# A change to a kernel

A Trainium2 kernel in raw Bass. Each change is traced through the code before it is run; then its result is given, and at the end why.

## The inputs

The reference program's inputs, by name, type and shape:

~~~text
x: float32 [1, 2048, 256]
ctx_1024: float32 [1, 1601, 256]
mask_BxSxS2_ik0: int32 [1, 2048, 1601]
g_xattn: float32 [2]
g_ffn: float32 [2]
L0_xattn_wq: float32 [256, 256]
L0_xattn_bq: float32 [256]
L0_xattn_wk: float32 [256, 256]
L0_xattn_bk: float32 [256]
L0_xattn_wv: float32 [256, 256]
L0_xattn_bv: float32 [256]
L0_xattn_wo: float32 [256, 256]
L0_xattn_bo: float32 [256]
L0_ffn_w1s: float32 [256, 1024]
L0_ffn_w2s: float32 [256, 1024]
L0_ffn_w3s: float32 [1024, 256]
L0_ffn_W1: float32 [8, 256, 1024]
L0_ffn_W2: float32 [8, 256, 1024]
L0_ffn_W3: float32 [8, 1024, 256]
L0_ffn_Wg: float32 [256, 8]
L1_xattn_wq: float32 [256, 256]
L1_xattn_bq: float32 [256]
L1_xattn_wk: float32 [256, 256]
L1_xattn_bk: float32 [256]
L1_xattn_wv: float32 [256, 256]
L1_xattn_bv: float32 [256]
L1_xattn_wo: float32 [256, 256]
L1_xattn_bo: float32 [256]
L1_ffn_W_gate_router: float32 [256, 8]
L1_ffn_expert_bias: float32 [8]
L1_ffn_Wg: float32 [8, 256, 192]
L1_ffn_Wu: float32 [8, 256, 192]
L1_ffn_Wd: float32 [8, 192, 256]
L1_ffn_Wg_s: float32 [256, 192]
L1_ffn_Wu_s: float32 [256, 192]
L1_ffn_Wd_s: float32 [192, 256]
~~~

## The kernel

This version passes the check below. Parts that the changes do not touch are left out, as marked.

~~~python
from contextlib import ExitStack
# ... lines 2 to 7 stand in the diff
ACT = mybir.ActivationFunctionType
AX = mybir.AxisListType
P = 128
T = 2048
D = 256
S = 1601
H = 16
DK = D // H
DB = D // P
QT = T // P
KT = -(-S // P)
# ... lines 19 to 28 stand in the diff
E = 8
RING = 3
# ... lines 31 to 36 stand in the diff
            eng.wait_ge(sem, value)
    else:
        eng.wait_ge(sem, value)
        if apart:
            eng.nop(nofuse=True)
class Scope:
    used = []
    def __init__(self, nc, ctx, stage):
        self.nc, self.ctx, self.stage = nc, ctx, stage
    def sb(self, name, shape, dt):
        return self.ctx.enter_context(self.nc.sbuf_tensor(f"{self.stage}_{name}", shape, dt))
    def ps(self, name, shape, dt):
        return self.ctx.enter_context(self.nc.psum_tensor(f"{self.stage}_{name}", shape, dt))
    def sem(self, name):
        made = self.ctx.enter_context(self.nc.semaphore(f"{self.stage}_{name}"))
        Scope.used.append(made.num)
        return made
def clear_semaphores(nc):
# ... lines 55 to 62 left out
    with nc.Block() as block:
        @block.gpsimd
# ... lines 65 to 75 stand in the diff
            pool.memset(const["ident"][:, :], 0.0).then_inc(filled, 1)
            pool.memset(const["ident_bf"][:, :], 0.0).then_inc(filled, 1)
            for n, m in enumerate((const["ident"], const["ident_bf"])):
                pool.wait_ge(filled, n + 1)
                pool.affine_select(out=m[:, :], in_=m[:, :], compare_op=ALU.not_equal, fill=1.0, base=0,
                                   pattern=[[-1, P]], channel_multiplier=1).then_inc(made, 1)
            pool.memset(const["ones"][:, :], 1.0).then_inc(filled, 1)
            pool.memset(const["zeros"][:, :], 0.0).then_inc(made, 1)
            pool.memset(const["earlier"][:, :], 1.0).then_inc(filled, 1)
            pool.wait_ge(filled, 4)
            pool.affine_select(out=const["earlier"][:, :], in_=const["earlier"][:, :], compare_op=ALU.is_gt, fill=0.0,
                               base=0, pattern=[[1, P]], channel_multiplier=-1).then_inc(made, 1)
            pool.wait_ge(made, 4)
            for n in range(const["number"].shape[1]):
                pool.memset(const["number"][:, n:n + 1], float(n)).then_inc(made, 1)
        @block.sync
        def _(sp):
# ... lines 93 to 98 stand in the diff
            act.activation(const["gates"][:, :], raw[:, :], ACT.Tanh).then_inc(gated, 1)
def prepare_context(nc, io, const, scratch, mask_q, unseen, x_now, stats):
    with ExitStack() as ctx:
        sc = Scope(nc, ctx, "ctx")
        order = "kvqo"
        names = [f"L{l}_xattn_w{w}" for w in order for l in range(2)]
        NW, WR, LOADS, VR = len(names), 4, 4, 2
# ... lines 106 to 108 left out
        c_t = sc.sb("c_t", [P, DB, S], F32)
        wk_t = sc.sb("wk_t", [P, 2, DB, D], F32)
# ... lines 111 to 118 stand in the diff
        ones = sc.sb("ones", [P, 1], BF16)
        bank = [sc.ps(f"bank{n}", [P, CH], F32) for n in range(4)]
        w_in = [sc.sem(f"w_in_{w}") for w in order]
        b_in, bv_in = sc.sem("b_in"), sc.sem("bv_in")
        c_in = [sc.sem(f"c_in{n}") for n in range(LOADS)]
        turned, copied = sc.sem("turned"), sc.sem("copied")
        b_turned, b_copied = sc.sem("b_turned"), sc.sem("b_copied")
        c_turned, c_copied = sc.sem("c_turned"), sc.sem("c_copied")
        k_ready, k_copied = sc.sem("k_ready"), sc.sem("k_copied")
        v_ready, v_added = sc.sem("v_ready"), sc.sem("v_added")
        v_stored = [sc.sem(f"v_stored{n}") for n in range(VR)]
        split = sc.sem("split")
        x_in, counted = sc.sem("x_in"), sc.sem("counted")
        k_stored = [sc.sem(f"k_stored{b}") for b in range(DB)]
# ... lines 133 to 137 left out
        chunks = [(l, b, c) for l, b in units for c in range(len(PIECES))]
        per = -(-(KT - 1) // LOADS)
        @block.gpsimd
        def _(pool):
# ... lines 142 to 144 left out
            for t in range(1, QT):
                pool.wait_ge(made, t + 1)
                pool.wait_ge(merged, t)
                pool.tensor_tensor(tile_sum[:, :], tile_sum[:, :], mask_q[:, t], ALU.add).then_inc(merged, 1)
        @block.sync
        def _(sp):
            def load_mask(t):
                if t >= 2:
                    sp.wait_ge(made, t - 1)
                sp.dma_start(raw[:, t % 2], io["mask_BxSxS2_ik0"][0, t * P:(t + 1) * P, :]).then_inc(landed[t % 2], 16)
            def load_weights(first, end):
                for n in range(first, end):
                    if n >= WR:
                        sp.wait_ge(turned, n - WR + 1)
# ... lines 159 to 162 left out
            load_mask(1)
            for n, (l, b) in enumerate(units):
# ... lines 165 to 171 stand in the diff
                    sp.dma_start(x_now[:, :, :], io["x"][0].rearrange("(t p) d -> p t d", p=P)).then_inc(x_in, 16)
            for kt in range(KT):
                kn = keys_of(kt)
                sp.wait_ge(v_added, kt + 1)
                sp.dma_start(scratch["v"][:, kt * P:kt * P + kn, :].rearrange("l p d -> p l d"), v_out[0:kn, kt % VR])\
# ... lines 177 to 181 left out
            for b in range(DB):
                sp.wait_ge(k_stored[b], 16 * 2 * PART)
        @block.tensor
        def _(pe):
            def turn_weight(n):
# ... lines 187 to 193 left out
                last.then_inc(turned, 1)
            for kt in range(KT):
                load = min(kt // per, LOADS - 1)
                pe.wait_ge(c_in[load], 16 if load < LOADS - 1 else 32)
                if kt >= 2:
                    pe.wait_ge(c_copied, kt - 1)
                kn = keys_of(kt)
# ... lines 201 to 207 left out
                turn_weight(n)
            pe.wait_ge(copied, 4)
# ... lines 210 to 216 stand in the diff
                                     start=(db == 0), stop=(db == DB - 1))
                last.then_inc(k_ready, 1)
            for kt in range(KT):
                if kt >= 2:
                    pe.wait_ge(v_added, kt - 1)
                kn = keys_of(kt)
                for db in range(DB):
# ... lines 224 to 230 stand in the diff
            pe.wait_ge(b_copied, 1)
            pe.wait_ge(merged, QT)
            for kt in range(KT):
                kn = keys_of(kt)
                pe.matmul(unseen[0:kn, kt:kt + 1], tile_sum[:, kt * P:kt * P + kn], ones[:, :], start=True, stop=True)
        @block.scalar
        def _(act):
# ... lines 238 to 241 left out
            act.dma_start(c_nat[0:keys_of(KT - 1), KT - 1], io["ctx_1024"][0, (KT - 1) * P:S, :])\
                .then_inc(c_in[LOADS - 1], 16)
            for n, name in enumerate(["L0_xattn_bq", "L0_xattn_bk", "L1_xattn_bq", "L1_xattn_bk"]):
                act.dma_start(b_nat[DB * n:DB * n + DB, :], io[name].rearrange("(b p) -> b p", p=P)).then_inc(b_in, 16)
            for l in range(2):
                for dst, name in ((bv[:, l], f"L{l}_xattn_bv"), (const["bo"][:, l], f"L{l}_xattn_bo")):
                    act.dma_start(dst, io[name].rearrange("(a n) -> a n", a=1).broadcast_to([P, D])).then_inc(bv_in, 16)
            def copy_weight(n):
                w, l = divmod(n, 2)
                dst = (wk_t[:, l], wv_t[:, :, l], const["wq_t"][:, l], const["wo_t"][:, l])[w]
                act.wait_ge(turned, n + 1)
                act.activation(dst, bank[n % 2][:, :].rearrange("p (b d) -> p b d", b=DB), ACT.Copy).then_inc(copied, 1)
            act.wait_ge(b_turned, 1)
            act.activation(const["bqk"][:, :], unseen[:, 0:4 * DB], ACT.Copy).then_inc(b_copied, 1)
            for n in range(4):
                copy_weight(n)
            act.wait_ge(b_copied, 1)
            for n, (l, b, c) in enumerate(chunks):
# ... lines 260 to 268 stand in the diff
        def _(dve):
            def convert(t):
                dve.wait_ge(landed[t % 2], 16 * (t // 2 + 1))
                dve.tensor_scalar(mask_q[:, t], raw[:, t % 2], 0.0, NEG, ALU.is_equal, ALU.mult).then_inc(made, 1)
            for kt in range(KT):
                kn = keys_of(kt)
                dve.wait_ge(c_turned, kt + 1)
                dve.tensor_copy(c_t[:, :, kt * P:kt * P + kn],
                                bank[2 + kt % 2][:, 0:DB * P].rearrange("p (b k) -> p b k", b=DB)[:, :, 0:kn])\
                    .then_inc(c_copied, 1)
# ... lines 279 to 288 stand in the diff
                dve.wait_ge(v_ready, kt + 1)
                if kt >= VR:
                    dve.wait_ge(v_stored[kt % VR], 16 * (kt // VR))
                dve.tensor_tensor(v_out[0:kn, kt % VR].rearrange("p l d -> p (l d)"), bank[2 + kt % 2][0:kn, :],
                                  bv[0:kn].rearrange("p l d -> p (l d)"), ALU.add).then_inc(v_added, 1)
                if AHEAD * len(units) + kt < QT:
                    convert(AHEAD * len(units) + kt)
# ... lines 296 to 311 stand in the diff
        self.KT = -(-size // P)
        self.late = late
        self.maxima_at = maxima_at
        self.copy_at = late + 1
        self.sums_at = min(late + 2, self.KT - 1)
        assert sum(n for _, n in pieces) == size and self.KT % RING == 1
    def keys_of(self, kt):
        return min(P, self.S - kt * P)
    def slice(self, k0, size):
        return slice(k0, k0 + size) if isinstance(self.first, int) else bass.ds(self.first + k0, size)
# ... lines 322 to 339 left out
def find_window(dve, turned, choice, window, ends_turned, stepped):
    first, last, start, fits, room = (choice[:, n:n + 1] for n in range(5))
    dve.wait_ge(ends_turned, 1)
    dve.tensor_reduce(first, turned[:, 0], AX.X, ALU.min).then_inc(stepped, 1)
    dve.tensor_reduce(last, turned[:, 1], AX.X, ALU.max).then_inc(stepped, 1)
    dve.wait_ge(stepped, 2)
    dve.tensor_scalar(start, first, float(S - WINDOW), None, ALU.min).then_inc(stepped, 1)
# ... lines 347 to 353 left out
def prepare_mask(nc, const, keys, mask_all, mask_q, mask_k):
    with ExitStack() as ctx:
        sc = Scope(nc, ctx, f"mask{keys.KT}")
        KT = keys.KT
        FIRST = min(8, KT)
        turn = [sc.ps(f"turn{n}", [P, 2 * FIRST * P], BF16) for n in range(2)]
        cut, turned, copied = sc.sem("cut"), sc.sem("turned"), sc.sem("copied")
# ... lines 361 to 377 stand in the diff
                    kn = keys.keys_of(kt)
                    last = pe.transpose(turn[t % 2][0:kn, kt * P:(kt + 1) * P], mask_q[:, t, kt * P:kt * P + kn],
                                        const["ident_bf"][:, :])
                last.then_inc(turned, 1)
        @block.scalar
        def _(act):
            for t in range(QT):
                act.wait_ge(turned, t + 1)
                src = turn[t % 2][:, :].rearrange("p (k q) -> p k q", q=P)
                for p, a, b in runs:
                    act.activation(mask_k[0:p, a:b, t * P:(t + 1) * P], src[0:p, a:b], ACT.Copy).then_inc(copied, 1)
def normalise(nc, const, stage, x_in, stats, x_nt, x_n):
    with ExitStack() as ctx:
        sc = Scope(nc, ctx, stage)
# ... lines 392 to 395 left out
        bank = [sc.ps(f"bank{n}", [P, CH], F32) for n in range(4)]
        spread, stable, rooted, inverted = (sc.sem(n) for n in ("spread", "stable", "rooted", "inverted"))
        scaled, turned = sc.sem("scaled"), sc.sem("turned")
# ... lines 399 to 425 left out
        def _(pe):
            for n in range(QT // 2):
                if n >= 4:
                    pe.wait_ge(copied[n % 2], (n - 4) // 2 + 1)
                for t in (2 * n, 2 * n + 1):
                    pe.wait_ge(scaled, t + 1)
                    for b in range(DB):
                        last = pe.transpose(bank[n % 4][:, ((t % 2) * DB + b) * P:((t % 2) * DB + b + 1) * P],
                                            x_n[:, t, b * P:(b + 1) * P], const["ident"][:, :])
                last.then_inc(turned, 1)
def project_queries(nc, const, scratch, l, x_nt, unseen=None, window=None):
# ... lines 437 to 444 stand in the diff
        bias_ready, numbered, scored, stepped = (sc.sem(n) for n in ("bias_ready", "numbered", "scored", "stepped"))
        if unseen is not None:
# ... lines 447 to 449 left out
            turned = unseen[0:1, 2 * P:4 * P].rearrange("a (n p) -> a n p", p=P)
# ... lines 451 to 453 left out
        halves = [(b, c) for b in range(DB) for c in range(0, NC, 2)]
        scale = float(DK) ** -0.5
        @block.gpsimd
        def _(pool):
            if unseen is not None:
                pool.iota(key_int[:, :], pattern=[[P, KT]], base=0, channel_multiplier=1).then_inc(numbered, 1)
                pool.wait_ge(numbered, 1)
                pool.tensor_copy(key[:, :], key_int[:, :]).then_inc(numbered, 1)
        @block.tensor
# ... lines 463 to 469 stand in the diff
                last.then_inc(ready, 1)
            if unseen is not None:
# ... lines 472 to 476 left out
        def _(act):
            act.activation(bias[:, :], const["bqk"][:, 2 * l * DB:(2 * l + 1) * DB], ACT.Copy, scale=scale)\
                .then_inc(bias_ready, 1)
# ... lines 480 to 505 stand in the diff
    tail_rows = S - (KT - 1) * P
# ... lines 507 to 521 stand in the diff
        p_bank = [sc.ps(f"p_bank{n}", [P, CH], F32) for n in range(RING)]
        o_bank = sc.ps("o_bank", [P, CH], F32)
        stack_in = [sc.sem(f"stack_in{n}") for n in range(RING)]
        values_in = sc.sem("values_in")
# ... lines 526 to 536 stand in the diff
        pv_done = sc.sem("pv_done")
# ... lines 538 to 546 stand in the diff
        assert ENTRIES % RING == 0
        def entries(mx, tail, fresh):
            steps, n = [], 0
            for s in range(KT):
                now = list(range(cuts[s], cuts[s + 1])) if mx else []
                if fresh and s == keys.maxima_at[0]:
                    now.insert(keys.maxima_at[1] if mx else 0, "maxima")
                now += ["sums"] * (s == keys.sums_at and tail)
                steps.append([(what, n + k) for k, what in enumerate(now)])
                n += len(now)
            return steps, n
        def entries_before(i):
# ... lines 559 to 564 stand in the diff
            return p_bank[ring_of(i, n)]
        def iterations(eng, body):
            def once(i):
                body(i, i % RING, i < H, i >= 2, 1 <= i <= H)
# ... lines 569 to 579 left out
        def pv_step(i, slot, s, tail, fresh):
            if s <= LATE:
                return (i - 2, (slot - 2) % RING, KT - LATE + s - 1) if tail else None
            return (i - 1, (slot - 1) % RING, s - 1 - LATE) if fresh else None
        @block.sync
# ... lines 585 to 594 stand in the diff
                    sp.wait_ge(tail_zero, 1)
                sp.dma_start(values[0:keys_of(kt), kt], scratch["v"][l, keys.slice(kt * P, keys_of(kt)), :])\
# ... lines 597 to 607 stand in the diff
                    load(i + 1, (slot + 1) % RING)
            def loop_body(i, slot, mx, tail, fresh):
                body(i, slot, mx, tail, fresh)
# ... lines 611 to 619 left out
            for i in range(H - RING, H + 1):
                body(i, i % RING, True, True, True)
            sp.wait_ge(cleared, 16 * len(clears))
        @block.gpsimd
        def _(pool):
# ... lines 625 to 632 stand in the diff
            def body(i, slot, mx, tail, fresh):
                if mx:
                    if not isinstance(i, int) or i >= RING:
                        wait(pool, pv_done, (i - 2) * KT, apart=True)
                    pool.tensor_copy(v_st[:, slot, :, 0:DK], values[:, :, bass.ds(i * DK, DK)]).then_inc(v_ready, 1)
# ... lines 638 to 644 stand in the diff
                if what == "maxima":
                    wait(pe, max_ready, i)
                    last = pe.transpose(bank[0:QT, 0:P], row_max[:, (slot - 1) % RING, :], const["ident"][:, :])
                elif what == "sums":
                    wait(pe, o_copied, i - 1)
                    for b in range(NC):
# ... lines 651 to 673 stand in the diff
                if kt == 0:
                    wait(pe, v_ready, h + 1)
                    if not isinstance(h, int) or h >= 1:
                        wait(pe, o_copied, h)
                wait(pe, exp_done, h * (2 * KT) + (2 * kt + 2))
# ... lines 679 to 683 left out
            def body(i, slot, mx, tail, fresh):
                if mx:
                    wait(pe, stack_in[slot], (i - slot) * (16 * LOADS // RING) + 16 * LOADS)
# ... lines 687 to 713 stand in the diff
                        wait(act, pv_done, (i - 1) * KT)
                        if not isinstance(i, int) or i >= 3:
                            wait(act, entry_ready, entries_before(i - 1) + sums_at)
                        act.activation(o_sb[:, :], o_bank[:, :], ACT.Copy).then_inc(o_copied, 1)
                    if now:
                        h, hs, kt = now
                        kn = keys_of(kt)
                        if not isinstance(h, int) or KT * h + kt >= RING:
# ... lines 722 to 734 stand in the diff
                if masked:
                    dve.tensor_tensor_reduce(junk[:, ring_of(i, n), 0:kn], bank_of(i, n)[:, 0:kn],
                                             mask_q[:, t, k0:k0 + kn], 1.0, -3.0e38, ALU.add, ALU.max, dst)\
                        .then_inc(entry_done, 1)
                else:
                    dve.tensor_reduce(dst, bank_of(i, n)[:, 0:kn], AX.X, ALU.max).then_inc(entry_done, 1)
# ... lines 741 to 755 stand in the diff
                dve.reciprocal(inv_sum[:, slot], sums[:, :, :, DK]).then_inc(inverted, 1)
                wait(dve, inverted, i - 1, apart=True)
                out = attn[:, :, bass.ds((i - 2) * DK, DK)].rearrange("p (c b) d -> p b c d", b=NC)
                dve.tensor_tensor(out, sums[:, :, :, 0:DK], inv_sum[:, slot].unsqueeze(3).to_broadcast([P, NC, NC, DK]),
                                  ALU.mult).then_inc(entry_done, 1)
            def body(i, slot, mx, tail, fresh):
                listed, many = entries(mx, tail, fresh)
# ... lines 763 to 770 left out
                if mx:
                    wait(dve, entry_done, entries_before(i) + many)
                    dve.tensor_reduce(row_max[:, slot, :], piece_max[:, slot], AX.X, ALU.max).then_inc(max_ready, 1)
# ... lines 774 to 777 left out
def attend_masked(nc, const, scratch, everything, attn, row_max, mask_all, window):
# ... lines 779 to 781 left out
    with nc.If(fits == 1):
        enter_branch(nc)
        with ExitStack() as masks:
            keys = Keys(start, WINDOW, [(0, WINDOW)], 2, (0, 2))
            sm = Scope(nc, masks, "window")
            mask_q, mask_k = sm.sb("mask_q", [P, QT, keys.S], BF16), sm.sb("mask_k", [P, keys.KT, T], BF16)
            prepare_mask(nc, const, keys, mask_all, mask_q, mask_k)
# ... lines 789 to 799 stand in the diff
        sc = Scope(nc, ctx, f"out{l}")
        x_in = x_now if x_src is None else sc.sb("x_in", [P, QT, D], F32)
        a_t = sc.sb("a_t", [P, DB, T], F32)
# ... lines 803 to 807 left out
        marked, turned = sc.sem("marked"), sc.sem("turned")
        copied = sc.sem("copied")
        ready, with_bias, added, counted = sc.sem("ready"), sc.sem("with_bias"), sc.sem("added"), sc.sem("counted")
# ... lines 811 to 884 left out
def route_and_share(nc, io, const, scratch, m, x_nt, x_n, acc, place, weight, slot_expert, resident=None):
    l, F, FW, FT, NS, K = m.l, m.F, m.FW, m.FT, m.NS, m.K
    with ExitStack() as ctx:
        sc = Scope(nc, ctx, f"share{l}")
# ... lines 889 to 891 left out
        bias = sc.sb("bias", [P, E], F32)
# ... lines 893 to 898 left out
        sums = sc.sb("sums", [P, 2, QT, E], F32)
# ... lines 900 to 1003 left out
        def _(dve):
            step = [0]
# ... lines 1006 to 1040 left out
            def place_tokens():
# ... lines 1042 to 1045 left out
                while d < QT:
                    dst = sums[:, now]
# ... lines 1048 to 1055 left out
                while d < E:
                    dst = ends[:, k]
# ... lines 1058 to 1085 left out
def run_slots(nc, io, const, scratch, m, slot_expert):
# ... lines 1087 to 1089 left out
    with ExitStack() as ctx:
        sc = Scope(nc, ctx, f"slots{l}")
        w_up = sc.sb("w_up", [P, 2, 2, DB, F], F32)
        w_dn = sc.sb("w_dn", [FW, 2, FT, D], F32)
        rows = sc.sb("rows", [P, 2, D], F32)
# ... lines 1095 to 1292 left out
def run_resident_slots(nc, const, scratch, m, slot_expert, resident):
    l, F, FW, FT, NS = m.l, m.F, m.FW, m.FT, m.NS
    HEAD, GROUP = 5, 3
    with ExitStack() as ctx:
        sc = Scope(nc, ctx, f"slots{l}")
        rows = sc.sb("rows", [P, NS, D], F32)
# ... lines 1299 to 1437 left out
def collect(nc, const, scratch, m, acc, place, weight, x_now, stats, x_dst):
    l, K = m.l, m.K
    with ExitStack() as ctx:
        sc = Scope(nc, ctx, f"collect{l}")
        back = sc.sb("back", [P, K, QT, D], F32)
        summed, final, stored, counted = sc.sem("summed"), sc.sem("final"), sc.sem("stored"), sc.sem("counted")
# ... lines 1444 to 1455 left out
        def _(sp):
            if x_dst is not None:
                for n in range(4):
                    sp.wait_ge(final, 4 * (n + 1))
                    sp.dma_start(x_dst.rearrange("(t p) d -> p t d", p=P)[:, 4 * n:4 * n + 4],
                                 x_now[:, 4 * n:4 * n + 4]).then_inc(stored, 16)
                sp.wait_ge(stored, 64)
        @block.vector
        def _(dve):
            for t in range(QT):
                dve.wait_ge(gathered[t], 16 * K)
                for k in range(K):
                    if l == 0:
                        dve.tensor_tensor(acc[:, t], acc[:, t], back[:, k, t], ALU.add).then_inc(summed, 1)
                    else:
                        dve.scalar_tensor_tensor(out=acc[:, t], in0=back[:, k, t], scalar=weight[:, k, t:t + 1],
                                                 in1=acc[:, t], op0=ALU.mult, op1=ALU.add).then_inc(summed, 1)
                    dve.wait_ge(summed, K * t + k + 1)
                dve.scalar_tensor_tensor(out=x_now[:, t], in0=acc[:, t], scalar=const["gates"][:, 2 + l:3 + l],
                                         in1=x_now[:, t], op0=ALU.mult, op1=ALU.add).then_inc(final, 1)
                if x_dst is None:
                    dve.wait_ge(final, t + 1)
                    dve.bn_stats(stats[:, t], x_now[:, t]).then_inc(counted, 1)
# ... lines 1479 to 1486 stand in the diff
    }
    with ExitStack() as ctx:
        sc = Scope(nc, ctx, "keep")
        const = {
            "ident": sc.sb("ident", [P, P], F32), "ident_bf": sc.sb("ident_bf", [P, P], BF16),
            "number": sc.sb("number", [P, Moe(1).NS], F32),
            "ones": sc.sb("ones", [P, P], F32), "zeros": sc.sb("zeros", [P, D], F32),
# ... lines 1494 to 1497 left out
            "wq_t": sc.sb("wq_t", [P, 2, DB, D], F32), "wo_t": sc.sb("wo_t", [P, 2, DB, D], F32),
            "bqk": sc.sb("bqk", [P, 4 * DB], F32),
# ... lines 1500 to 1506 stand in the diff
                clear_semaphores(nc)
            with ExitStack() as part:
                layer = Scope(nc, part, f"keep_a{l}")
                mask_all = unseen = window = None
                if l == 0:
                    mask_all, window = layer.sb("mask_all", [P, QT, S], BF16), layer.sb("window", [1, 2], I32)
# ... lines 1513 to 1520 left out
                attn = layer.sb("attn", [P, QT, D], F32) if l else x_now
                row_max = layer.sb("row_max", [P, RING, QT], F32)
# ... lines 1523 to 1552 left out
def kernel(**inputs):
# ... lines 1554 to 1558 left out
    arrays, io = {}, {}
    for name in _INS:
        a = _np.ascontiguousarray(inputs[name])
        arrays[f"in_{name}_dram"] = a
        io[name] = nc.dram_tensor(f"in_{name}_dram", a.shape, _mybir.dt.from_np(a.dtype), kind="ExternalInput").ap()
# ... lines 1564 to 1568 left out
~~~

## The check

Each version is built for the chip and then run in the instruction-level simulator with its race detector on. The run must end, and the outputs must be finite and agree with the reference within bounds. A version can fail by a data race, a semaphore race, a deadlock, NaN or inf, wrong values, a read of memory that it has not written, or a refusal by the build. The simulator fills memory that was never written with NaN and refuses most reads of bytes that still belong to an earlier tile. The race detector takes semaphore waits and drains, with what follows from them, as order. Queue order serves between TensorE's matmuls and transposes, except in the row-tile case below; on another engine it does not order a compute instruction's write after an earlier compute instruction's read, whatever the distance. It also counts as data races, when nothing orders them, two engines on one PSUM bank and 32-partition quadrant, reads included; two matmuls from different row tiles of one tiling mode into one bank and quadrant; and two Pool instructions in which different Q7 cores both read or both write the same 16 partitions, the cores being counted from each operand's start partition. A wait on an engine's compute instruction covers its earlier compute instructions. Most reads of SBUF or PSUM bytes last written under another tensor's name are refused, padding included.

## Change 1, to the kernel above

~~~diff
--- before.py
+++ after.py
@@ -2,6 +2,7 @@
 import concourse.bass as bass
 from concourse import mybir
 F32 = mybir.dt.float32
+F32R = mybir.dt.float32r
 BF16 = mybir.dt.bfloat16
 I32 = mybir.dt.int32
 ALU = mybir.AluOpType
@@ -19,10 +20,11 @@
 CH = 512
 NC = T // CH
 HALF = 1024
-PART = 3
-ROWS = 6 * DK
+PART = 2
+ROWS = 3 * DK
 AUG = ROWS + PART
-PIECES = [(0, 401), (401, 400), (801, 400), (1201, 400)]
+SIDE = P // 2
+PIECES = [(0, 402), (402, 400), (802, 400), (1202, 399)]
 VW = 32
 NEG = -float(2 ** 100)
 WINDOW = CH
@@ -31,6 +33,8 @@
 assert sum(n for _, n in PIECES) == S
 def keys_of(kt):
     return min(P, S - kt * P)
+def even(n):
+    return n + n % 2
 def wait(eng, sem, value, apart=False):
     if isinstance(value, int):
         if value > 0:
@@ -65,11 +69,12 @@
         def _(pool):
             for first, end in runs:
                 pool.sem_clear(range(first, end))
-def make_constants(nc, io, const):
+def make_constants(nc, io, const, scratch):
     with ExitStack() as ctx:
         sc = Scope(nc, ctx, "const")
         filled, made, gates_in, gated = sc.sem("filled"), sc.sem("made"), sc.sem("gates_in"), sc.sem("gated")
         raw = sc.sb("raw_gates", [P, 4], F32)
+        ones_stored = sc.sem("ones_stored")
         block = ctx.enter_context(nc.Block())
         @block.gpsimd
         def _(pool):
@@ -93,6 +98,10 @@
             for n, g in enumerate(("g_xattn", "g_ffn")):
                 sp.dma_start(raw[:, 2 * n:2 * n + 2],
                              io[g].rearrange("(a n) -> a n", a=1).broadcast_to([P, 2])).then_inc(gates_in, 16)
+            sp.wait_ge(filled, 4)
+            sp.dma_start(scratch["ones"].rearrange("r (a q) -> (r a) q", q=P), const["ones"][0:PART * (KT + 1), :])\
+                .then_inc(ones_stored, 16)
+            sp.wait_ge(ones_stored, 16)
         @block.scalar
         def _(act):
             act.wait_ge(gates_in, 32)
@@ -111,8 +120,7 @@
         wv_t = sc.sb("wv_t", [P, DB, 2, D], F32)
         bv = sc.sb("bv", [P, 2, D], F32)
         k_full = sc.sb("k_full", [P, DB, S], F32)
-        k_rest = sc.sb("k_rest", [P, S], F32)
-        k_part = sc.sb("k_part", [P, PART, DB, S], BF16)
+        k_part = sc.sb("k_part", [P, PART, DB, S], F32)
         v_out = sc.sb("v_out", [P, VR, 2, D], F32)
         raw = sc.sb("raw", [P, 2, S], I32)
         tile_sum = sc.sb("tile_sum", [P, S], BF16)
@@ -165,7 +173,10 @@
                 for t in range(2 + AHEAD * n, 2 + AHEAD * (n + 1)):
                     load_mask(t)
                 for part in range(PART):
-                    sp.wait_ge(split, 5 * n + (1, 3, 5)[part])
+                    if part == 0:
+                        sp.wait_ge(k_copied, 2 * len(PIECES) * (n + 1))
+                    else:
+                        sp.wait_ge(split, n + 1)
                     sp.dma_start(scratch["k"][l, part, b * P:(b + 1) * P, :], k_part[:, part, b]).then_inc(k_stored[b], 16)
                 if n == 0:
                     load_weights(WR, NW)
@@ -210,7 +221,7 @@
             pe.wait_ge(c_copied, KT)
             for n, (l, b, c) in enumerate(chunks):
                 if n >= 2:
-                    pe.wait_ge(k_copied, n - 1)
+                    pe.wait_ge(k_copied, 2 * (n - 1))
                 k0, kn = PIECES[c]
                 for db in range(DB):
                     last = pe.matmul(bank[n % 2][:, 0:kn], wk_t[:, l, db, b * P:(b + 1) * P], c_t[:, db, k0:k0 + kn],
@@ -224,7 +235,7 @@
                     last = pe.matmul(bank[2 + kt % 2][0:kn, :], c_t[:, db, kt * P:kt * P + kn],
                                      wv_t[:, db].rearrange("p l d -> p (l d)"), start=(db == 0), stop=(db == DB - 1))
                 last.then_inc(v_ready, 1)
-            pe.wait_ge(k_copied, len(chunks))
+            pe.wait_ge(k_copied, 2 * len(chunks))
             for n in range(4, NW):
                 turn_weight(n)
             pe.wait_ge(one_made, 1)
@@ -260,9 +271,12 @@
                 k0, kn = PIECES[c]
                 act.wait_ge(k_ready, n + 1)
                 if c == 0 and l == 1:
-                    act.wait_ge(split, 5 * b + 2)
-                act.activation(k_full[:, b, k0:k0 + kn], bank[n % 2][:, 0:kn], ACT.Identity,
-                               bias=const["bqk"][:, (2 * l + 1) * DB + b:(2 * l + 1) * DB + b + 1]).then_inc(k_copied, 1)
+                    act.wait_ge(split, b + 1)
+                    act.wait_ge(k_stored[b], 16)
+                for dst in (k_full[:, b], k_part[:, 0, b].bitcast(F32R)):
+                    act.activation(dst[:, k0:k0 + kn], bank[n % 2][:, 0:kn], ACT.Identity,
+                                   bias=const["bqk"][:, (2 * l + 1) * DB + b:(2 * l + 1) * DB + b + 1])\
+                        .then_inc(k_copied, 1)
             for n in range(4, NW):
                 copy_weight(n)
         @block.vector
@@ -279,10 +293,11 @@
             for n, (l, b) in enumerate(units):
                 for t in range(AHEAD * n, AHEAD * (n + 1)):
                     convert(t)
-                dve.wait_ge(k_copied, len(PIECES) * (n + 1))
+                dve.wait_ge(k_copied, 2 * len(PIECES) * (n + 1))
                 if l:
                     dve.wait_ge(k_stored[b], 16 * PART)
-                split_parts(dve, k_full[:, b], k_rest[:, :], [k_part[:, part, b] for part in range(PART)], split, 5 * n)
+                dve.tensor_tensor(k_part[:, 1, b].bitcast(F32R), k_full[:, b], k_part[:, 0, b], ALU.subtract)\
+                    .then_inc(split, 1)
             dve.wait_ge(bv_in, 64)
             for kt in range(KT):
                 kn = keys_of(kt)
@@ -296,16 +311,6 @@
             dve.wait_ge(x_in, 16)
             for t in range(QT):
                 dve.bn_stats(stats[:, t], x_now[:, t]).then_inc(counted, 1)
-def split_parts(dve, full, rest, parts, split, base):
-    dve.tensor_copy(parts[0], full).then_inc(split, 1)
-    dve.wait_ge(split, base + 1)
-    dve.tensor_tensor(rest, full, parts[0], ALU.subtract).then_inc(split, 1)
-    dve.wait_ge(split, base + 2)
-    dve.tensor_copy(parts[1], rest).then_inc(split, 1)
-    dve.wait_ge(split, base + 3)
-    dve.tensor_tensor(rest, rest, parts[1], ALU.subtract).then_inc(split, 1)
-    dve.wait_ge(split, base + 4)
-    dve.tensor_copy(parts[2], rest).then_inc(split, 1)
 class Keys:
     def __init__(self, first, size, pieces, late, maxima_at):
         self.first, self.S, self.pieces = first, size, pieces
@@ -361,17 +366,14 @@
         block = ctx.enter_context(nc.Block())
         kl = keys.keys_of(KT - 1)
         runs = [(p, a, b) for p, a, b in ((P, 0, min(FIRST, KT - 1)), (P, FIRST, KT - 1), (kl, KT - 1, KT)) if a < b]
-        whole = mask_q is mask_all
         @block.vector
         def _(dve):
-            if not whole:
-                for t in range(QT):
-                    dve.tensor_copy(mask_q[:, t], mask_all[:, t, keys.slice(0, keys.S)]).then_inc(cut, 1)
+            for t in range(QT):
+                dve.tensor_copy(mask_q[:, t], mask_all[:, t, keys.slice(0, keys.S)]).then_inc(cut, 1)
         @block.tensor
         def _(pe):
             for t in range(QT):
-                if not whole:
-                    pe.wait_ge(cut, t + 1)
+                pe.wait_ge(cut, t + 1)
                 if t >= 2:
                     pe.wait_ge(copied, len(runs) * (t - 1))
                 for kt in range(KT):
@@ -437,8 +439,7 @@
     with ExitStack() as ctx:
         sc = Scope(nc, ctx, f"q{l}")
         full = sc.sb("full", [P, DB, T], F32)
-        rest = sc.sb("rest", [P, DB, T], F32)
-        part = sc.sb("part", [P, PART, DB, T], BF16)
+        part = sc.sb("part", [P, PART, DB, T], F32)
         bias = sc.sb("bias", [P, DB], F32)
         bank = [sc.ps(f"bank{n}", [P, CH], F32) for n in range(4)]
         ready, added, split, stored = sc.sem("ready"), sc.sem("added"), sc.sem("split"), sc.sem("stored")
@@ -463,7 +464,7 @@
         def _(pe):
             for n, (b, c) in enumerate(tiles):
                 if n >= 4:
-                    pe.wait_ge(added, n - 3)
+                    pe.wait_ge(added, 2 * (n - 3))
                 for db in range(DB):
                     last = pe.matmul(bank[n % 4][:, :], const["wq_t"][:, l, db, b * P:(b + 1) * P],
                                      x_nt[:, db, c * CH:(c + 1) * CH], start=(db == 0), stop=(db == DB - 1))
@@ -480,26 +481,30 @@
             act.wait_ge(bias_ready, 1)
             for n, (b, c) in enumerate(tiles):
                 act.wait_ge(ready, n + 1)
-                act.activation(full[:, b, c * CH:(c + 1) * CH], bank[n % 4][:, :], ACT.Identity, bias=bias[:, b:b + 1],
-                               scale=scale).then_inc(added, 1)
+                for dst in (full[:, b], part[:, 0, b].bitcast(F32R)):
+                    act.activation(dst[:, c * CH:(c + 1) * CH], bank[n % 4][:, :], ACT.Identity, bias=bias[:, b:b + 1],
+                                   scale=scale).then_inc(added, 1)
         @block.vector
         def _(dve):
             if unseen is not None:
                 find_ends(dve, unseen, key, score, ends, numbered, scored)
             for n, (b, c) in enumerate(halves):
                 at = slice(c * CH, (c + 2) * CH)
-                dve.wait_ge(added, 2 * (n + 1))
-                split_parts(dve, full[:, b, at], rest[:, b, at], [part[:, k, b, at] for k in range(PART)], split, 5 * n)
+                dve.wait_ge(added, 4 * (n + 1))
+                dve.tensor_tensor(part[:, 1, b, at].bitcast(F32R), full[:, b, at], part[:, 0, b, at], ALU.subtract)\
+                    .then_inc(split, 1)
             if unseen is not None:
                 find_window(dve, turned, choice, window, ends_turned, stepped)
         @block.sync
         def _(sp):
             for n, (b, c) in enumerate(halves):
                 at = slice(c * CH, (c + 2) * CH)
-                for k in range(PART):
-                    sp.wait_ge(split, 5 * n + (1, 3, 5)[k])
-                    sp.dma_start(scratch["q"][k, b * P:(b + 1) * P, at], part[:, k, b, at]).then_inc(stored, 16)
-            sp.wait_ge(stored, 16 * len(halves) * PART)
+                sp.wait_ge(added, 4 * (n + 1))
+                for k in range(2):
+                    sp.dma_start(scratch["q"][k, b * P:(b + 1) * P, at], part[:, 0, b, at]).then_inc(stored, 16)
+                sp.wait_ge(split, n + 1)
+                sp.dma_start(scratch["q"][2, b * P:(b + 1) * P, at], part[:, 1, b, at]).then_inc(stored, 16)
+            sp.wait_ge(stored, 16 * len(halves) * 3)
 def attend(nc, const, scratch, l, keys, attn, row_max, mask_q=None, mask_k=None):
     masked = mask_q is not None
     S, KT, LATE, PIECES, NP, keys_of = keys.S, keys.KT, keys.late, keys.pieces, len(keys.pieces), keys.keys_of
@@ -507,15 +512,15 @@
     NS = Moe(l).NS
     with ExitStack() as ctx:
         sc = Scope(nc, ctx, f"attend{l}_{KT}")
-        k_st = sc.sb("k_st", [AUG, RING, S], BF16)
-        q_st = sc.sb("q_st", [AUG, RING, T], BF16)
+        SP = even(S)
+        k_st = sc.sb("k_st", [P, RING, SP], F32)
+        q_st = sc.sb("q_st", [P, RING, HALF], F32)
         values = sc.sb("values", [P, KT, D], F32)
         v_st = sc.sb("v_st", [P, RING, KT, VW], F32)
         probs = sc.sb("probs", [P, RING, T], F32)
         piece_max = sc.sb("piece_max", [P, RING, QT, NP], F32)
         junk = sc.sb("junk", [P, RING, PIECES[0][1]], BF16)
-        m_rest = sc.sb("m_rest", [QT, P], F32)
-        m_part = sc.sb("m_part", [QT, RING, PART, P], BF16)
+        m_part = sc.sb("m_part", [QT, RING, PART, P], F32)
         o_sb = sc.sb("o_sb", [P, CH], F32)
         inv_sum = sc.sb("inv_sum", [P, RING, NC, NC], F32)
         s_bank = [sc.ps(f"s_bank{n}", [P, HALF], F32) for n in range(2)]
@@ -526,11 +531,12 @@
         cleared = sc.sem("cleared")
         tail_zero = sc.sem("tail_zero")
         fixed = sc.sem("fixed")
+        ones_in = sc.sem("ones_in")
         v_ready = sc.sem("v_ready")
         entry_ready = sc.sem("entry_ready")
         entry_done = sc.sem("entry_done")
         max_ready = sc.sem("max_ready")
-        max_split = sc.sem("max_split")
+        max_high = sc.sem("max_high")
         max_in = sc.sem("max_in")
         score_ready = sc.sem("score_ready")
         exp_done = sc.sem("exp_done")
@@ -538,9 +544,7 @@
         o_copied = sc.sem("o_copied")
         inverted = sc.sem("inverted")
         block = ctx.enter_context(nc.Block())
-        LOADS = 9
-        GROUPS_K = [(0, 3), (3, 2), (5, 1)]
-        GROUPS_Q = [(0, 0), (1, 0), (2, 0), (3, 1), (4, 1), (5, 2)]
+        LOADS = 6
         PER = QT * NP
         cuts = [PER * s // KT for s in range(KT + 1)]
         ENTRIES = PER + 2
@@ -559,6 +563,12 @@
             if isinstance(i, int) and i < 2:
                 return PER * i
             return i * ENTRIES - 3 if not isinstance(i, int) or i <= H else H * ENTRIES - 1
+        def number_of(entry, *heads):
+            return next(n for step in entries(*heads)[0] for what, n in step if what == entry)
+        def tile_of(what):
+            pair, side = divmod(what, 2)
+            t, c = divmod(pair, NP)
+            return side * (QT // 2) + t, c
         def ring_of(i, n):
             return ((entries_before(i) if isinstance(i, int) else 0) + n) % RING
         def bank_of(i, n):
@@ -585,10 +595,13 @@
         def _(sp):
             def load(h, slot):
                 ch = bass.ds(h * DK, DK)
-                for g, n in GROUPS_K:
-                    sp.dma_start(k_st[g * DK:(g + n) * DK, slot], scratch["k"][l, 0:n, ch, keys.slice(0, S)]).then_inc(stack_in[slot], 16)
-                for g, n in GROUPS_Q:
-                    sp.dma_start(q_st[g * DK:(g + 1) * DK, slot], scratch["q"][n, ch, :]).then_inc(stack_in[slot], 16)
+                for a in range(2):
+                    at = a * SIDE
+                    sp.dma_start(q_st[at:at + ROWS, slot], scratch["q"][:, ch, a * HALF:(a + 1) * HALF])\
+                        .then_inc(stack_in[slot], 16)
+                    for g, n in ((0, 2), (2, 1)):
+                        sp.dma_start(k_st[at + g * DK:at + (g + n) * DK, slot, 0:S],
+                                     scratch["k"][l, 0:n, ch, keys.slice(0, S)]).then_inc(stack_in[slot], 16)
             load(0, 0)
             for kt in range(KT):
                 if kt == KT - 1 and tail_rows < P:
@@ -597,11 +610,13 @@
                     .then_inc(values_in, 16)
             def body(i, slot, mx, tail, fresh):
                 if fresh:
-                    wait(sp, max_split, i * 3)
+                    wait(sp, entry_done, entries_before(i) + number_of("maxima", mx, tail, fresh) + 1)
                     prev = (slot - 1) % RING
-                    for n in range(PART):
-                        sp.dma_start(q_st[ROWS + n:ROWS + n + 1, prev].rearrange("a (t q) -> a t q", q=P),
-                                     m_part[:, prev, n, :]).then_inc(max_in, 16)
+                    for a in range(2):
+                        for n in range(PART):
+                            at = a * SIDE + ROWS + n
+                            sp.dma_start(q_st[at:at + 1, prev].rearrange("a (t q) -> a t q", q=P),
+                                         m_part[a * QT // 2:(a + 1) * QT // 2, prev, n, :]).then_inc(max_in, 16)
                 if not isinstance(i, int) or i + 1 < H:
                     if tail:
                         wait(sp, score_ready, (i - 1) * (2 * KT), apart=True)
@@ -625,8 +640,8 @@
             if tail_rows < P:
                 pool.memset(values[:, KT - 1], 0.0).then_inc(tail_zero, 1)
                 pool.wait_ge(tail_zero, 1)
-            pool.memset(k_st[ROWS:AUG, :, :], 1.0).then_inc(fixed, 1)
-            pool.wait_ge(fixed, 1)
+            if SP > S:
+                pool.memset(k_st[:, :, S:SP], 0.0).then_inc(fixed, 1)
             pool.memset(v_st[:, :, :, DK:DK + 1], 1.0).then_inc(fixed, 1)
             pool.memset(v_st[:, :, :, DK + 1:VW], 0.0).then_inc(fixed, 1)
             pool.wait_ge(values_in, 16 * KT)
@@ -638,7 +653,8 @@
             iterations(pool, body)
         @block.tensor
         def _(pe):
-            pe.wait_ge(fixed, 3)
+            pe.wait_ge(fixed, 2 + (SP > S))
+            pe.wait_ge(ones_in, 16 * 2 * RING)
             def entry(i, slot, what, n):
                 wait(pe, entry_done, entries_before(i) + (n - RING + 1))
                 bank = bank_of(i, n)
@@ -651,23 +667,45 @@
                         last = pe.transpose(bank[:, b * P:(b + 1) * P], o_sb[:, b * P:(b + 1) * P],
                                             const["ident"][:, :])
                 else:
-                    t, c = divmod(what, NP)
+                    t, c = tile_of(what)
                     k0, kn = PIECES[c]
-                    last = pe.matmul(bank[:, 0:kn], q_st[0:ROWS, slot, t * P:(t + 1) * P],
-                                     k_st[0:ROWS, slot, k0:k0 + kn], start=True, stop=True)
+                    a, t = divmod(t, QT // 2)
+                    rows = slice(a * SIDE, a * SIDE + ROWS)
+                    last = pe.matmul(bank[:, 0:even(kn)], q_st[rows, slot, t * P:(t + 1) * P].bitcast(F32R),
+                                     k_st[rows, slot, k0:k0 + even(kn)].bitcast(F32R), start=True, stop=True)
                 last.then_inc(entry_ready, 1)
+            def products(hs, kt, half, start, stop):
+                kn = keys_of(kt)
+                for a in range(2):
+                    rows = slice(a * SIDE, a * SIDE + AUG)
+                    last = pe.matmul(s_bank[half][0:kn, a * CH:(a + 1) * CH],
+                                     k_st[rows, hs, kt * P:kt * P + kn].bitcast(F32R),
+                                     q_st[rows, hs, half * CH:(half + 1) * CH].bitcast(F32R), start=start, stop=stop)
+                return last
+            def masks(kt, half, start, stop):
+                kn = keys_of(kt)
+                for a in range(2):
+                    q0 = a * HALF + half * CH
+                    if mask_k is not None:
+                        last = pe.matmul(s_bank[half][0:kn, a * CH:(a + 1) * CH], const["ident_bf"][0:kn, 0:kn],
+                                         mask_k[0:kn, kt, q0:q0 + CH], start=start, stop=stop)
+                        continue
+                    for j in range(CH // P):
+                        last = pe.matmul(s_bank[half][0:kn, a * CH + j * P:a * CH + (j + 1) * P],
+                                         mask_q[:, q0 // P + j, kt * P:kt * P + kn], const["ident_bf"][:, :],
+                                         start=start and j == 0, stop=stop)
+                return last
             def scores(h, hs, kt, half):
-                kn = keys_of(kt)
                 if not isinstance(h, int) or 2 * (KT * h + kt) + half >= 2:
-                    wait(pe, exp_done, h * (2 * KT) + (2 * kt + half - 1))
-                for c in range(2):
-                    q0 = half * HALF + c * CH
-                    out = s_bank[half][0:kn, c * CH:(c + 1) * CH]
-                    last = pe.matmul(out, k_st[:, hs, kt * P:kt * P + kn], q_st[:, hs, q0:q0 + CH],
-                                     start=True, stop=not masked)
-                    if masked:
-                        last = pe.matmul(out, const["ident_bf"][0:kn, 0:kn], mask_k[0:kn, kt, q0:q0 + CH],
-                                         start=False, stop=True)
+                    wait(pe, exp_done, h * (2 * KT) + (2 * kt + half - 1), apart=True)
+                if not masked:
+                    last = products(hs, kt, half, True, True)
+                elif half == 0:
+                    products(hs, kt, half, True, False)
+                    last = masks(kt, half, False, True)
+                else:
+                    masks(kt, half, True, False)
+                    last = products(hs, kt, half, False, True)
                 last.then_inc(score_ready, 1)
             def times_values(h, hs, kt):
                 kn = keys_of(kt)
@@ -687,27 +725,33 @@
                 listed, _ = entries(mx, tail, fresh)
                 for s in range(KT):
                     now, before = score_step(i, slot, s, tail, fresh), pv_step(i, slot, s, tail, fresh)
+                    if masked:
+                        for what, n in listed[s][0:2]:
+                            entry(i, slot, what, n)
                     if now and now[2] == 0:
-                        wait(pe, max_in, i * (16 * PART))
+                        wait(pe, max_in, i * (16 * 2 * PART))
                     if now:
                         scores(*now, 0)
-                    for what, n in listed[s][0:2]:
-                        entry(i, slot, what, n)
+                    if not masked:
+                        for what, n in listed[s][0:2]:
+                            entry(i, slot, what, n)
                     if now:
                         scores(*now, 1)
-                    for what, n in listed[s][2:3]:
+                    for what, n in listed[s][2:4]:
                         entry(i, slot, what, n)
                     if before:
                         times_values(*before)
-                    for what, n in listed[s][3:]:
+                    for what, n in listed[s][4:]:
                         entry(i, slot, what, n)
             iterations(pe, body)
-        def number_of_sums(*heads):
-            return next(n for step in entries(*heads)[0] for what, n in step if what == "sums") + 1
         @block.scalar
         def _(act):
+            for a in range(2):
+                for n in range(RING):
+                    act.dma_start(k_st[a * SIDE + ROWS:a * SIDE + AUG, n, 0:S], scratch["ones"][:, 0:S])\
+                        .then_inc(ones_in, 16)
             def body(i, slot, mx, tail, fresh):
-                sums_at = number_of_sums(not isinstance(i, int) or i <= H, True, True)
+                sums_at = number_of("sums", not isinstance(i, int) or i <= H, True, True) + 1
                 for s in range(KT):
                     now = score_step(i, slot, s, tail, fresh)
                     if s == keys.copy_at and tail:
@@ -722,13 +766,14 @@
                             wait(act, pv_done, h * KT + (kt - 2))
                         for half in range(2):
                             wait(act, score_ready, h * (2 * KT) + (2 * kt + half + 1))
-                            act.activation(probs[0:kn, (kt + hs) % RING, half * HALF:(half + 1) * HALF],
-                                           s_bank[half][0:kn, :], ACT.Exp).then_inc(exp_done, 1)
+                            out = probs[0:kn, (kt + hs) % RING].rearrange("p (a c q) -> p a c q", a=2, c=2)
+                            act.activation(out[:, :, half], s_bank[half][0:kn, :].rearrange("p (a q) -> p a q", a=2),
+                                           ACT.Exp).then_inc(exp_done, 1)
             iterations(act, body)
         @block.vector
         def _(dve):
             def piece(i, slot, what, n):
-                t, c = divmod(what, NP)
+                t, c = tile_of(what)
                 k0, kn = PIECES[c]
                 dst = piece_max[:, slot, t, c:c + 1]
                 wait(dve, entry_ready, entries_before(i) + (n + 1), apart=masked)
@@ -741,15 +786,10 @@
             def split_max(i, prev, n):
                 wait(dve, entry_ready, entries_before(i) + (n + 1))
                 turned = bank_of(i, n)[0:QT, 0:P]
-                dve.tensor_scalar(m_part[:, prev, 0], turned, -1.0, None, ALU.mult).then_inc(max_split, 1)
-                wait(dve, max_split, (i - 1) * 3 + 1)
-                dve.scalar_tensor_tensor(out=m_rest[:, :], in0=turned, scalar=-1.0, in1=m_part[:, prev, 0],
-                                         op0=ALU.mult, op1=ALU.subtract).then_inc(max_split, 1)
-                wait(dve, max_split, (i - 1) * 3 + 2)
-                dve.tensor_copy(m_part[:, prev, 1], m_rest[:, :]).then_inc(entry_done, 1)
-                wait(dve, entry_done, entries_before(i) + (n + 1))
-                dve.tensor_tensor(m_part[:, prev, 2], m_rest[:, :], m_part[:, prev, 1], ALU.subtract)\
-                    .then_inc(max_split, 1)
+                dve.tensor_scalar(m_part[:, prev, 0].bitcast(F32R), turned, -1.0, None, ALU.mult).then_inc(max_high, 1)
+                wait(dve, max_high, i)
+                dve.scalar_tensor_tensor(out=m_part[:, prev, 1].bitcast(F32R), in0=turned, scalar=-1.0,
+                                         in1=m_part[:, prev, 0], op0=ALU.mult, op1=ALU.subtract).then_inc(entry_done, 1)
             def norm(i, slot, n):
                 wait(dve, entry_ready, entries_before(i) + (n + 1))
                 sums = bank_of(i, n)[:, :].rearrange("p (b c v) -> p b c v", b=NC, v=VW)
@@ -789,11 +829,7 @@
             attend(nc, const, scratch, 0, keys, attn, row_max, mask_q, mask_k)
     with nc.Else():
         enter_branch(nc)
-        with ExitStack() as masks:
-            sm = Scope(nc, masks, "everything")
-            mask_k = sm.sb("mask_k", [P, KT, T], BF16)
-            prepare_mask(nc, const, everything, mask_all, mask_all, mask_k)
-            attend(nc, const, scratch, 0, everything, attn, row_max, mask_all, mask_k)
+        attend(nc, const, scratch, 0, everything, attn, row_max, mask_all)
     clear_semaphores(nc)
 def project_out(nc, const, l, attn, row_max, x_src, x_now, stats):
     with ExitStack() as ctx:
@@ -1479,8 +1515,9 @@
 def flamingo_kernel(nc, io, out):
     Scope.used.clear()
     scratch = {
-        "k": nc.dram_tensor("k_parts", [2, PART, D, S], BF16, kind="Internal").ap(),
-        "q": nc.dram_tensor("q_parts", [PART, D, T], BF16, kind="Internal").ap(),
+        "k": nc.dram_tensor("k_parts", [2, PART, D, S], F32, kind="Internal").ap(),
+        "q": nc.dram_tensor("q_parts", [3, D, T], F32, kind="Internal").ap(),
+        "ones": nc.dram_tensor("ones_rows", [PART, (KT + 1) * P], F32, kind="Internal").ap(),
         "v": nc.dram_tensor("v_rows", [2, S, D], F32, kind="Internal").ap(),
         "sorted": [nc.dram_tensor(f"sorted{l}", [Moe(l).NS * P, D], F32, kind="Internal").ap() for l in range(2)],
         "back": [nc.dram_tensor(f"back{l}", [Moe(l).NS * P, D], F32, kind="Internal").ap() for l in range(2)],
@@ -1500,7 +1537,7 @@
             "bo": sc.sb("bo", [P, 2, D], F32),
         }
         x_now, stats = sc.sb("x_now", [P, QT, D], F32), sc.sb("stats", [P, QT, 6], F32)
-        make_constants(nc, io, const)
+        make_constants(nc, io, const, scratch)
         everything = Keys(0, S, PIECES, 4, (1, 2))
         for l in range(2):
             if l:
~~~

### Trace

1. Hunks, in order.
- F32R is named. PART is 2, ROWS 48, AUG 50, SIDE 64. PIECES becomes 402/400/400/399, and `even` is added.
- `make_constants` stores ones to `scratch["ones"]` under `ones_stored`.
- Context: `k_rest` goes and `k_part` is F32. `k_copied` counts twice per chunk, `split` once per unit, and ACT gains a wait on `k_stored[b]`.
- `split_parts` is removed. `prepare_mask` always cuts.
- `project_queries`: `part` is F32, `added` doubles, and there are three stores per half.
- `attend`: `k_st` and `q_st` hold two sides at partitions 0 and 64. New are `ones_in`, `max_high`, `tile_of`, `number_of`, `products` and `masks`. SP's maxima wait moves from `max_split` to `entry_done`.
- The Else branch drops `mask_k`. Scratch shapes change.

2. Ones store. `filled` receives ident, ident_bf, ones and earlier, so `wait_ge(filled, 4)` covers the ones memset. The destination is 2*1792 = 28*128 elements and the source is 28 rows of 128. ACT's six loads read 1601 of 1792 columns, and `16 * 2 * RING` = 96 matches six. The `ones_stored` wait closes the DRAM order.

3. Context counts. Each chunk now gives two `k_copied`. PE waits `2 * (n - 1)`, so at n = 2 it waits 2, which is both readers of chunk 0. Unit n needs 2*4*(n+1) = 8, 16, 24, 32. SP's part 0 and DVE use those values. `split` reaches n+1 after unit n. These agree.

4. Who protects `k_part[:, 0, b]` before layer 1 overwrites it? The writer is now ACT, at l = 1. Its readers are DVE's subtraction, closed by `act.wait_ge(split, b + 1)`, and the part 0 DMA of layer 0, for which the new line is `act.wait_ge(k_stored[b], 16)`. Which increments can bring that semaphore to 16?
- SP issues part 0 for (0, b) after `k_copied`, with +16 on `k_stored[b]`.
- SP then waits `split >= n + 1` and issues part 1 for (0, b), with +16 on the same `k_stored[b]`.
- Nothing on SP waits for part 0's completion between them. `split` follows DVE's subtraction, not the first DMA.
So for b = 0 two DMAs can be in flight on one semaphore, and the wait wants 16 of an eventual 32.

5. Could sharing the SP queue order them? In its page on DMA, the Trainium skill says completion is not FIFO per issuing engine, and that two in-flight DMAs on one semaphore let a lower threshold pass before the earlier one has landed. The value 16 can be met by part 1's increments, or by a mixture of both. ACT would then overwrite `k_part[:, 0, 0]` while part 0's DMA still reads it. DVE's later `wait_ge(k_stored[b], 16 * PART)` = 32 comes after ACT's writes. The suspicion stands: a partial threshold over unordered increments. The same holds for b = 1.

6. Other shared semaphores. `stored` in `project_queries` is waited only at its total, 16*4*3. `stack_in[slot]` receives 6 loads per head, and PE waits (i-slot)*32+96: slot 0 at i = 3 gives 192, which is two full heads. `max_in` gets four DMAs per head and PE waits 64*i. The next head's maxima follow PE's pass of that wait. These are full totals.

7. Query layout. `q` rows are (hi, hi, lo) and `k` rows are (hi, lo, hi), 48 in all. Their products omit only lo*lo. Rows 48 and 49 hold ones against the max parts. Query tile 8 maps to side 1, column 0. The exp output view (a c q)[:, :, half] addresses q = a*1024 + half*512, as `products` does.

8. Never-written bytes. Piece 3 reads `k_st` to 1202+400 = 1602 = SP. Column 1601 is filled by Pool over 128 partitions, and `fixed` is waited at 3. When S = 512, SP = S and the wait is 2.

9. PSUM. `s_bank[half]` spans two banks. In `products` side 0 writes the first and side 1 the second, so its two row tiles never share a bank there. Entries reusing a `p_bank` wait for `entry_done` of entry n-3. In `masks` for half 1, `start` only at j = 0 clears the bits. Blocks 1 to 3 overwrite, and `products` then adds. In half 0 `products` starts. With M = 65 both write the same quadrants.

10. SP's new maxima wait uses `number_of("maxima", mx, tail, fresh)`. SP's final loop is `for i in range(H - RING, H + 1): body(i, i % RING, True, True, True)`, so at i = 16 it passes mx = True. The other engines, through `once`, use `i < H`, which is False.
- Full keys: PER = 64, cuts[1] = 4, and the maxima position is 2, so number_of gives 6. entries_before(16) = 16*66-3 = 1053, and SP waits for 1060.
- Actual entries at i = 16 are maxima and sums, and at i = 17 sums. The final total is 1056.
- PE waits for `max_in` 1024, but SP has supplied 960. Both stop.
- Window keys: entries_before(16) = 285 and SP wants 288. Before the first score PE has supplied only the maxima, 286. It stops likewise.
This is a second fault, certain once attention reaches its last head.

11. Space. In the context, `k_rest` frees 6404 bytes and `k_part` grows by 25616-19212 = 6404. The query stage shrinks. In the Else branch, a `mask_k` of 13*2048*2 bytes goes. No pressure appears.

12. Ranking. The `k_stored[b] >= 16` wait lies in `prepare_context`, before any attention, and its ambiguity does not depend on timing. The attention hang is certain but comes later. The forecast is a semaphore race first. If the detector takes one queue's DMAs as ordered, the run would stop in the deadlock of step 10 instead.

Verdict before the run: it fails with a semaphore race (chance of passing: 3 in 100).

### Result

The version failed with a semaphore race.

~~~text
SemaphoreRace: Activation (I-529) waits for semaphore $164 ctx_k_stored0 >= 16, which can be met by SP (I-196) (incremented it to 16) and also by SP (I-198) (incremented it to 32): on hardware the wait may pass after either.
~~~

## Trying a fix

Steps 4 and 5 found it: SP's I-196 and I-198 are the part 0 and part 1 stores of layer 0, raising `ctx_k_stored0` to 16 and 32, and Activation's I-529 wants only 16. Waiting for both removes the ambiguity. Step 10's separate fault is mended too.

~~~diff
--- before.py
+++ after.py
@@ -273,5 +273,5 @@
                 if c == 0 and l == 1:
                     act.wait_ge(split, b + 1)
-                    act.wait_ge(k_stored[b], 16)
+                    act.wait_ge(k_stored[b], 16 * PART)
                 for dst in (k_full[:, b], k_part[:, 0, b].bitcast(F32R)):
                     act.activation(dst[:, k0:k0 + kn], bank[n % 2][:, 0:kn], ACT.Identity,
@@ -634,5 +634,5 @@
                     body(j + u, (4 + u) % RING, True, True, True)
             for i in range(H - RING, H + 1):
-                body(i, i % RING, True, True, True)
+                body(i, i % RING, i < H, True, True)
             sp.wait_ge(cleared, 16 * len(clears))
         @block.gpsimd
~~~

ACT now needs 32, both layer 0 stores. Layer 1's stores follow ACT's copies through `k_copied`, so their increments come after this wait and cannot spoil DVE's wait for 32 either. At i = 16, SP wants 1054 or 286, which DVE reaches. No space changes. The remaining risk is a further fault in attention's row tiles or fp32r operands, not yet reached by a run. Chance of passing: 66 in 100.

The patched version passed the check.

The pass confirms both hunks together (not run on a chip); no run tested the `i < H` hunk alone. The wait for 32 is a cure. It gives up the overlap of the part 1 store with ACT's copies of layer 1, which a semaphore per part would keep. DVE's own wait for `16 * PART` now follows from ACT's through `k_copied`, so it adds no order. No other printed wait needs the same mending. The order of `units`, layer 0 before layer 1, stands in left-out lines; `act.wait_ge(split, b + 1)` agrees with it.

## Why change 1 failed

The deciding rule comes from the message, and the Trainium skill's page on DMA supports it: completion is not FIFO per issuing engine, and two DMAs in flight on one semaphore can fill a count before the earlier one has landed. A chip could therefore overwrite keys that are still being stored (not run). Before the change, DVE wrote `k_part`, behind `dve.wait_ge(k_stored[b], 16 * PART)`.

The trace in hindsight. Steps 4 and 5 decided it. The result settles step 12's doubt for these two stores: sharing SP's queue does not order their completions.

Step 10's second fault recounts correctly. The first score it means is that of head 15, and `score_step`, which places it, stands in left-out lines. No run shows this hang. A wait on another engine's count has to be computed with the flags that engine runs with.

To carry over. When a buffer's writer moves to another engine, recount its wait on the readers' DMA semaphore. If several DMAs that may be in flight together share that semaphore, a wait on it for less than their full total does not show that one particular DMA has finished.
